# Vision transformer layer: patch embedding, windowed attention, top-two expert feed-forward

A Trainium2 kernel in raw Bass, and a series of changes to it. Each change is traced through the code, then its result is given.

The kernel cuts 12608 tokens into 53 blocks of 240 and runs them through a software pipeline: each engine executes its own `body(t)` for 62 rounds and works in one round on several blocks at different stages. The tensor engine forms embeddings, projections, scores, router and expert products in PSUM banks such as `near`, `far` and `token_bank`. The vector and scalar engines normalise, split values into fp16 high and low parts, apply the softmax and copy out of PSUM, while the Pool engine scatters rows by expert and adds finished rows to `out`. From round 53 on, expert batches of 384 rows run beside the last attention blocks, each with six up-projection chunks followed by gelu, a down product and scatter-adds. Only counting semaphores order the engines, and ring buffers are reused once a wait shows that their last reader has finished.

## The inputs

The reference program's inputs, by name, type and shape:

~~~text
x: float32 [64, 3, 224, 224]
L0_tok_W: float32 [192, 768]
L0_tok_b: float32 [192]
L0_tok_class_token: float32 [1, 192]
L0_tok_pos_embed: float32 [197, 192]
L0_attn_w_qkv: float32 [192, 576]
L0_attn_w_proj: float32 [192, 192]
L0_attn_b_proj: float32 [192]
L0_ffn_router_w: float32 [8, 192]
L0_ffn_w1: float32 [8, 192, 768]
L0_ffn_b1: float32 [8, 768]
L0_ffn_w2: float32 [8, 768, 192]
L0_ffn_b2: float32 [8, 192]
~~~

## The kernel

This version passes the check below. Parts that the changes do not touch are left out, as marked.

~~~python
from contextlib import ExitStack
import numpy as np
import concourse.bass as bass
from concourse import mybir
F32 = mybir.dt.float32
F16 = mybir.dt.float16
BF16 = mybir.dt.bfloat16
U16 = mybir.dt.uint16
U32 = mybir.dt.uint32
I32 = mybir.dt.int32
ALU = mybir.AluOpType
ACT = mybir.ActivationFunctionType
AX = mybir.AxisListType
IMGS, CHANS, SIDE, NPATCH = 64, 3, 224, 14
PATCH = SIDE // NPATCH
SEQ = NPATCH * NPATCH + 1
D = 192
DIN = CHANS * PATCH * PATCH
KIN = DIN // 128
HEADS, DH = 12, 16
REACH = 6
TOKENS = IMGS * SEQ
WINDOWS, QUERIES, KEYS = 8, 30, 42
TRIO, QUADS = 3, 4
VKEYS, VCOLS = TRIO * KEYS, HEADS * (DH + 1)
SPAN = WINDOWS * QUERIES
ROWS = SPAN // 2
BLOCKS = -(-TOKENS // SPAN)
GROUPS = -(-BLOCKS // 2)
KEY_WIDTH = SPAN + 2 * REACH
H_RING, QK_RING, RING = 6, 3, 4
TAB_PARTS, TAB_ROWS = 110, 440
assert QUERIES + 2 * REACH == KEYS and TRIO * QUADS == HEADS and TAB_ROWS >= SEQ - 1 + SPAN
EXPERTS, FF = 8, 768
MF = FF // 128
WS = 64.0
EPS = 1e-5
MASKED = -1e30
CHOSEN = 2
NUMBER_AT = 2 * D
WEIGHT_AT = NUMBER_AT + 2
PAYLOAD = WEIGHT_AT + 2 * EXPERTS
BATCH = 384
PARTS = BATCH // 128
UPS = 4
REGION = TOKENS + BATCH
SPARE = EXPERTS * REGION
BATCHES = (CHOSEN * TOKENS + EXPERTS * (BATCH - 1)) // BATCH
HEAD = 11
EARLY_GROUP, EARLY_AT = 20, 51
EARLY_BLOCKS = 2 * (EARLY_GROUP + 1)
TWO_FROM, WIDE_FROM = 4, 9
LATE = BATCHES - HEAD
EARLY_STEPS, TABLE_STEPS = 23, 42
# ... lines 55 to 57 left out
THIRD_UP, THIRD_SHIFT = 171, 9
assert PARTS == 3 and all(n * THIRD_UP >> THIRD_SHIFT == n // 3 for n in range((TOKENS + BATCH) // 128 + 1))
STEPS, COUNTS_READ = 26, 13
PART_AT = (0, 5, 11, COUNTS_READ, STEPS)
STACK = [list(range(128)), list(range(128, 192)) + list(range(64)), list(range(64, 192))]
PRODUCTS = [(0, 0, 0), (1, 1, 0), (2, 2, 0), (0, 0, 1), (1, 1, 1)]
def need(eng, sem, value):
    if not isinstance(value, int) or value > 0:
        eng.wait_ge(sem, value)
# ... lines 67 to 69 left out
def pipeline(eng, body):
    for t in range(BLOCKS + 9):
        body(t)
def runs(t, behind):
    return behind <= t < BLOCKS + behind
def tile_rows(block, n):
    return max(0, min(ROWS, TOKENS - SPAN * block - ROWS * n))
def groups(t, behind):
    return (t - behind) // 2, (t - behind) % 2 == 0 and runs(t, behind)
PIECES = 3
PIECE_AT = [4, 5, 6, *range(9, BLOCKS, 2)][:PIECES * EXPERTS]
# ... lines 81 to 90 left out
def vit_tower(nc, xt, w_embed, bias_tab, pos, w_qk, w_v, w_p, b_p, router, w1, b1, w2, b2,
              ident, band, above, numbers, token_no, fill, region_at, base_at, out):
    sorted_dram = nc.dram_tensor("sorted_scratch", (SPARE + BATCH, PAYLOAD), U16).ap()
    v_handle = nc.dram_tensor("v_scratch", (BLOCKS * SPAN + 2 * REACH, VCOLS), F32)
    v_dram = v_handle.ap()
    tab_dram = nc.dram_tensor("tab_scratch", (TAB_ROWS, D), F32).ap()
    with ExitStack() as ctx:
        def sb(name, shape, dt):
            return ctx.enter_context(nc.sbuf_tensor(name, shape, dt))
        def pb(name, shape, dt):
            return ctx.enter_context(nc.psum_tensor(name, shape, dt))
        def sem(name):
            return ctx.enter_context(nc.semaphore(name))
# ... lines 104 to 211 left out
        counts = mixed[0:ROWS, 2 * VCOLS:2 * VCOLS + 5 * EXPERTS].rearrange("p (n e) -> p n e", e=EXPERTS)
        names = ("first_in rows_in tab_set tab_out load_c zero_mem pad_set weights embedded h1_set stats1 aggr1 rstd1 normed1 hi1 lo1 turned1 xT_set qk_done "
                 "qk_hi_set qk_main qk_lo_set k_diag_set v_done v_set v_out v_in norm_done o_hi_set "
                 "max_set scored shifted exp_set prob_turned p_set "
                 "o_lo_set o_turned oT_set proj_done h2_set stats2 aggr2 rstd2 normed2 hi2 lo2 den_set "
                 "pv_done var1 var2 setup1 setup2 turned2 xT2_set routed logit_set step weighed marks_set counted staged split_hi split_lo h2_out "
                 "numbers_in zeros_out fill_in filled end_set table_step b1_in up_done gelu_done hi_done lo_done down_done y_set biased meta_set memory carried").split()
        s = {n: sem(n) for n in names}
        s_patch = [sem(f"patches_in{k}") for k in range(2)]
        s_tab = [sem(f"tab_in{k}") for k in range(2)]
        s_band = [sem(f"band_in{k}") for k in range(2)]
        s_sent = [sem(f"sent{k}") for k in range(RING)]
        s_rows = [sem(f"rows_in{k}") for k in range(4)]
        s_xT = [sem(f"xT_in{k}") for k in range(4)]
        s_added = [sem(f"added{k}") for k in range(2)]
        SENT, ADDED = 16 * 2 * CHOSEN, 16 * PARTS
        KDMA, VDMA = 16 * HEADS, 16 * TRIO
# ... lines 229 to 239 left out
        def last(u, back=0):
            return isinstance(u, int) and u >= BATCHES - 1 - back
        def nth_load(block):
            return 16 * (block // 2 + 1)
# ... lines 244 to 358 left out
        def _(pool):
# ... lines 360 to 371 left out
            pool.memset(k_diag[:], 0.0).then_inc(s["zero_mem"], 1)
            pool.memset(carrier[:], 0.0).then_inc(s["memory"], 1)
            def add_rows(u, k, p):
                pool.wait_ge(s["y_set"], u + 1)
                need(pool, s_added[1 - k % 2], ADDED * (2 * p + (k + 1) // 2))
                need(pool, s["carried"], u)
                if isinstance(u, int) and u == 0:
                    pool.wait_ge(s["memory"], 1)
                pool.tensor_tensor(carrier[:, 1:2], carrier[:, 0:1], carrier[:, 0:1], ALU.mult).then_inc(s["carried"], 1)
                for n in range(PARTS):
                    pool.indirect_dma_start(out=out, out_offset=bass.IndirectOffsetOnAxis(ap=token[k][:, n:n + 1], axis=0),
                                            in_=y[k % 2][:, n, :], in_offset=None, compute_op=ALU.add).then_inc(s_added[k % 2], 16)
            def rsqrt(mv, rs, number, n_th):
                pool.wait_ge(s["aggr" + number], n_th)
# ... lines 386 to 388 left out
                pool.tensor_tensor(rs[:], mv[:, :, 1], half_pow[0:ROWS, :], ALU.pow).then_inc(s["rstd" + number], 1)
            def scatter(block, n):
                ring, rows = block // 2 % (RING // 2), tile_rows(block, n)
                for j in range(CHOSEN):
                    at = place[ring][0:rows, 2 * (block % 2) + n, j:j + 1]
                    pool.indirect_dma_start(out=sorted_dram, out_offset=bass.IndirectOffsetOnAxis(ap=at, axis=0),
                                            in_=payload[0:rows, 2 * (block % RING) + n, :], in_offset=None).then_inc(s_sent[block % RING], 16)
            def body(t):
                f, c, d, b = t, t - 4, t - 5, t - 6
                if t > BLOCKS and runs(t, 9):
                    scatter(t - 9, 1)
                if runs(t, 6):
                    pool.wait_ge(s["hi2"], b + 1)
                    at = 2 * (b % RING)
                    dst = payload[:, at:at + 2, :].bitcast(F16)
                    pool.tensor_tensor(dst[:, :, D:2 * D], xn2[:], dst[:, :, 0:D], ALU.subtract).then_inc(s["lo2"], 1)
                if t > BLOCKS + 1:
                    u = t - BLOCKS - 2
                    if u == 0:
                        pool.wait_ge(s["h2_out"], 16 * EARLY_BLOCKS)
                        pool.wait_ge(s["zeros_out"], 16)
                    add_rows(u, u % 4, u // 4)
                if t >= BLOCKS:
# ... lines 412 to 417 left out
                if runs(t, 0):
                    pool.wait_ge(s["hi1"], f + 1)
                    need(pool, s["turned1"], f)
                    pool.tensor_tensor(xs1[:, :, D:], xn1[:], xs1[:, :, 0:D], ALU.subtract).then_inc(s["lo1"], 1)
                if t < BLOCKS and runs(t, 5):
                    rsqrt(mv2, rs2, "2", d + 1)
# ... lines 424 to 435 left out
            for k in range(2):
                pool.wait_ge(s_added[k], ADDED * ((BATCHES + 1 - k) // 2))
        @block.scalar
        def _(act):
# ... lines 440 to 443 left out
            for name, w in weights32.items():
                act.mul(weights16[name][0][:], w, WS).then_inc(s["weights"], 1)
            act.wait_ge(s["setup1"], 32)
            for row in (0, 32):
                act.mul(bp[row:row + 1, :], bp32[row:row + 1, :], WS).then_inc(s["weights"], 1)
            def pieces(bank):
                return bank[:].bitcast(F16)[:, 0:6 * ROWS].rearrange("p (n c r) -> p n c r", n=2, c=3)
            def gelu(u, k, m):
                if m == 0:
                    if isinstance(u, int) and u == 0:
                        act.wait_ge(s["table_step"], EARLY_STEPS)
                    act.wait_ge(s["meta_set"], u + 1)
                act.wait_ge(s["up_done"], MF * u + m + 1)
                need(act, s["lo_done"], MF // 2 * (u - 1) + m // 2 + 1)
                act.activation(act_out[:, m, :], bank_of(u, m), ACT.Gelu, bias=bias[k % 2][:, m:m + 1], scale=1.0 / WS).then_inc(s["gelu_done"], 1)
            def body(t):
                f, g, a, c, d, b = t, t - 1, t - 3, t - 4, t - 5, t - 6
                v = t - BLOCKS
                def early(*chunks):
                    for m in chunks:
                        if v >= 0:
                            gelu(v, v % 4, m)
# ... lines 466 to 473 left out
                if runs(t, 3) and a < BLOCKS - 3:
                    if a == 0:
                        act.wait_ge(s["zeros_out"], 16)
                    act.wait_ge(s["qk_lo_set"], min(a + 2, BLOCKS))
                    need(act, s["scored"], 2 * a)
                    for h in range(8, HEADS):
                        act.dma_start(*key_halves(h, a)).then_inc(s["k_diag_set"], 16)
                def exponentials():
                    act.wait_ge(s["shifted"], 2 * (c + 1))
                    act.activation(flat, flat, ACT.Exp, scale=DH ** -0.5 / (WS * WS)).then_inc(s["exp_set"], 1)
                def high_routed():
                    act.wait_ge(s["normed2"], b + 1)
                    need(act, s_sent[b % RING], SENT * (b // RING))
                    at = 2 * (b % RING)
                    act.copy(payload[:, at:at + 2, 0:D].bitcast(F16), xn2[:]).then_inc(s["hi2"], 1)
                grp, due = groups(t, 8)
                def second_share():
                    act.wait_ge(s["step"], STEPS * grp + PART_AT[1] + 2)
                    act.activation(ratio[:], second[:], ACT.Exp).then_inc(s["weighed"], 1)
                def features():
                    act.wait_ge(s["turned1"], g + 1)
                    need(act, s["v_done"], g)
                    act.copy(xT1.rearrange("p c (n r) -> p n c r", n=2), pieces(token_bank)).then_inc(s["xT_set"], 1)
                def attended():
                    act.wait_ge(s["o_turned"], d + 1)
                    need(act, s["proj_done"], d)
                    act.copy(oT[:].rearrange("p c (x q) -> p c x q", q=QUERIES),
                             far[:].bitcast(F16)[:, 0:6 * 128].rearrange("p (c x r) -> p c x r", c=3, r=32)[:, :, :, 0:QUERIES]).then_inc(s["oT_set"], 1)
                def routed_features():
                    act.wait_ge(s["turned2"], b + 1)
                    need(act, s["routed"], b)
                    act.copy(xT2[:].rearrange("p n c r -> p (n c r)"), token_bank[:].bitcast(F16)[:, 0:6 * ROWS]).then_inc(s["xT2_set"], 1)
                def probabilities():
                    need(act, s["pv_done"], c)
                    for n in range(2):
                        act.wait_ge(s["prob_turned"], 2 * c + n + 1)
                        act.copy(pT[:, n].rearrange("p m q -> p (m q)"), scores[0:VKEYS, n, :]).then_inc(s["p_set"], 1)
                if v < 0:
                    if runs(t, 4):
                        exponentials()
                    if runs(t, 6):
                        high_routed()
                    if due:
                        second_share()
                    if runs(t, 1):
                        features()
                    if runs(t, 5):
                        attended()
                    if runs(t, 6):
                        routed_features()
                    if runs(t, 4):
                        probabilities()
                else:
                    if runs(t, 1):
                        features()
                    if runs(t, 5):
                        attended()
                    early(1)
                    if runs(t, 4):
                        exponentials()
                    if due:
                        second_share()
                    if runs(t, 6):
                        high_routed()
                    early(2)
                    if runs(t, 4):
                        probabilities()
                    if runs(t, 6):
                        routed_features()
                    early(3)
                if runs(t, 6):
                    act.wait_ge(s["routed"], b + 1)
                    if b % 2 == 0:
                        need(act, s["marks_set"], b // 2)
                    at = 2 * (b % 2)
                    act.mul(logit[:, at:at + 2, :], far[0:ROWS, 0:2 * EXPERTS].rearrange("p (n e) -> p n e", n=2), 1.0 / WS)\
                       .then_inc(s["logit_set"], 1)
                if runs(t, 1):
                    act.wait_ge(s["qk_done"], g + 1)
                    need(act, s["scored"], 2 * (g - 2))
                    act.copy(qk16[g % QK_RING][:, :, 0, REACH:REACH + SPAN], qk[:, 0:3, 0:SPAN]).then_inc(s["qk_hi_set"], 1)
                    act.wait_ge(s["v_done"], g + 1)
                    need(act, s["v_out"], 16 * g)
                    if t == 1:
                        act.wait_ge(s["zero_mem"], 2)
                    act.copy(v_rows[:, :, :, 0:DH], token_bank[0:ROWS, 0:2 * D].rearrange("p (n x e) -> p n x e", n=2, e=DH)).then_inc(s["v_set"], 1)
                early(4, 5)
                if runs(t, 0):
                    act.wait_ge(s["normed1"], f + 1)
                    need(act, s["turned1"], f)
                    act.copy(xs1[:, :, 0:D], xn1[:]).then_inc(s["hi1"], 1)
                if runs(t, 5):
                    act.wait_ge(s["h2_set"], d + 1)
                    at = SPAN * d
                    if d < BLOCKS - 1:
                        act.dma_start(out[at:at + SPAN, :].rearrange("(n p) c -> p n c", n=2), h2[:]).then_inc(s["h2_out"], 16)
                    else:
                        for n in range(2):
                            rows = tile_rows(d, n)
                            act.dma_start(out[at + ROWS * n:at + ROWS * n + rows, :], h2[0:rows, n, :]).then_inc(s["h2_out"], 16)
                if piece == 0:
                    act.wait_ge(s["staged"], 32 * (e + 1))
                    act.mul(w1s[0][:, e, 0, :], stage1[:, 0, :], WS).then_inc(s["split_hi"], 1)
                if piece == 1:
                    act.mul(w1s[0][:, e, 1:3, :], stage1[:, 1:3, :], WS).then_inc(s["split_hi"], 1)
# ... lines 579 to 595 left out
        def _(dve):
            dve.wait_ge(s["rows_in"], 32)
            dve.tensor_tensor(bias_rows, bias_rows, pos_rows, ALU.add).then_inc(s["tab_set"], 1)
            def statistics(h, st, mv, number, n_th):
                need(dve, s["rstd" + number], n_th - 1)
                for n in range(2):
                    ins = dve.bn_stats(st[:, n, :], h[:, n, :])
                ins.then_inc(s["stats" + number], 1)
                need_apart(dve, s["stats" + number], n_th, (s["rows_in"], 32))
                for n in range(2):
                    ins = dve.bn_aggr(mv[:, n, :], st[:, n, :])
                ins.then_inc(s["aggr" + number], 1)
            def normalise(h, mv, rs, xn, number, n_th):
                dve.wait_ge(s["rstd" + number], n_th)
                need(dve, s["lo" + number], n_th - 1)
                for n in range(2):
                    ins = dve.tensor_scalar(xn[:, n, :], h[:, n, :], mv[:, n, 0:1], rs[:, n:n + 1], ALU.subtract, ALU.mult)
                ins.then_inc(s["normed" + number], 1)
            def over_experts(x):
                return x[:].unsqueeze(2).to_broadcast(T8)
            def route_steps(grp, part):
                gk, ring, tiles = grp % 2, grp % (RING // 2), 2 * min(2, BLOCKS - 2 * grp)
                count = [PART_AT[part]]
                def then(ins):
                    count[0] += 1
                    ins.then_inc(s["step"], 1)
                    dve.wait_ge(s["step"], STEPS * grp + count[0])
                def choose(j):
                    then(dve.tensor_reduce(best[:], tmp[:], AX.X, ALU.max))
                    then(dve.tensor_tensor(chosen[j][:], tmp[:], over_experts(best), ALU.is_equal))
                ranks = rank[:].unsqueeze(1).to_broadcast(T8)
                if part == 0:
                    dve.wait_ge(s["logit_set"], min(2 * grp + 2, BLOCKS))
                    then(dve.tensor_reduce(top[:], logit[:], AX.X, ALU.max))
                    then(dve.tensor_tensor(logit[:], logit[:], over_experts(top), ALU.subtract))
                    then(dve.scalar_tensor_tensor(out=tmp[:], in0=logit[:], scalar=0.0, in1=ranks, op0=ALU.is_ge, op1=ALU.mult))
                    choose(0)
                if part == 1:
                    then(dve.scalar_tensor_tensor(out=logit[:], in0=chosen[0][:], scalar=MASKED, in1=logit[:], op0=ALU.mult, op1=ALU.add))
                    then(dve.tensor_reduce(second[:], logit[:], AX.X, ALU.max))
                    then(dve.tensor_tensor(tmp[:], logit[:], over_experts(second), ALU.is_ge))
                    then(dve.tensor_tensor(tmp[:], tmp[:], ranks, ALU.mult))
                    choose(1)
                    dve.tensor_tensor(marks[:], chosen[0][:], chosen[1][:], ALU.add).then_inc(s["marks_set"], 1)
                if part == 2:
                    dve.wait_ge(s["counted"], grp + 1)
                    old, new = region_end[gk], region_end[1 - gk]
                    then(dve.tensor_tensor(tmp[:], counts[:, 0:4, :], old[0:ROWS, :].unsqueeze(1).to_broadcast(T8), ALU.add))
                    then(dve.tensor_tensor(new[0:ROWS, :], counts[:, 4, :], old[0:ROWS, :], ALU.add))
                if part == 3:
                    for j in range(CHOSEN):
                        then(dve.tensor_tensor(scaled[j][:], chosen[j][:], tmp[:], ALU.mult))
                        then(dve.tensor_reduce(place_f[:, :, j], scaled[j][:], AX.X, ALU.add))
                    then(dve.tensor_scalar(place[ring][:, 0:tiles], place_f[:, 0:tiles], 0.0, None, ALU.add))
                    dve.wait_ge(s["weighed"], grp + 1)
                    then(dve.tensor_scalar(best[:], ratio[:], 1.0, None, ALU.add))
                    then(dve.reciprocal(best[:], best[:]))
                    then(dve.tensor_tensor(ratio[:], ratio[:], best[:], ALU.mult))
                    for j, share in enumerate((best, ratio)):
                        then(dve.scalar_tensor_tensor(out=scaled[j][:], in0=chosen[j][:], scalar=1.0, in1=over_experts(share),
                                                      op0=ALU.mult, op1=ALU.mult))
                    mine = payload[:, 4 * ring:4 * ring + tiles, :]
                    then(dve.tensor_tensor(mine[:, :, WEIGHT_AT:PAYLOAD].bitcast(F32), scaled[0][:, 0:tiles], scaled[1][:, 0:tiles], ALU.add))
                    then(dve.tensor_scalar(mine[:, :, NUMBER_AT:WEIGHT_AT].bitcast(U32).rearrange("p n c -> p (n c)"), token_at[:, 0:tiles], 0.0, None, ALU.add))
                    then(dve.tensor_scalar(token_at[:], token_at[:], 2.0 * SPAN, None, ALU.add))
                assert count[0] == PART_AT[part + 1], count[0]
# ... lines 662 to 670 left out
            def count_batches(space, ends, rounding, starts, slots):
                (_, _, *prefix, _, _, count, count_i), cleared = table_parts(space, slots)
                count_i = count_i.bitcast(I32)
                then(dve.memset(cleared, 0.0))
                then(dve.tensor_tensor(count, ends, starts[:, 0:EXPERTS], ALU.subtract))
                then(dve.tensor_scalar(count_i, count, float(rounding), None, ALU.add))
                then(dve.tensor_scalar(count_i, count_i, 7, None, ALU.logical_shift_right))
                then(dve.tensor_scalar(count_i, count_i, float(THIRD_UP), None, ALU.mult))
                then(dve.tensor_scalar(count_i, count_i, THIRD_SHIFT, None, ALU.logical_shift_right))
                then(dve.tensor_copy(prefix[0][:, EXPERTS:], count_i))
                for n in range(3):
                    then(dve.tensor_tensor(prefix[n + 1][:, EXPERTS:], prefix[n][:, EXPERTS:], prefix[n][:, EXPERTS - 2 ** n:2 * EXPERTS - 2 ** n], ALU.add))
            def list_batches(space, starts, first_slot, slots):
                MAP = [1, slots, EXPERTS + 1]
                (begun, total, *prefix, spare, first, _, _), _ = table_parts(space, slots)
                begun = begun.rearrange("p (b e) -> p b e", e=EXPERTS + 1)
                begins = prefix[3][:, EXPERTS - 1:]
                then(dve.scalar_tensor_tensor(out=first[:, 1:], in0=begins, scalar=-float(BATCH), in1=starts, op0=ALU.mult, op1=ALU.add))
                step_up = spare[:, 0:EXPERTS + 1]
                then(dve.tensor_tensor(step_up, first[:, 1:], first[:, 0:EXPERTS + 1], ALU.subtract))
                each = number[:, 0:slots]
                then(dve.tensor_tensor(begun, each.unsqueeze(2).to_broadcast(MAP), begins.unsqueeze(1).to_broadcast(MAP), ALU.is_ge))
                then(dve.tensor_reduce(total, begun[:, :, 1:EXPERTS], AX.X, ALU.add))
                then(dve.tensor_scalar(batch_expert[:, first_slot:first_slot + slots], total, 0.0, None, ALU.add))
                then(dve.tensor_tensor(begun, begun, step_up.unsqueeze(1).to_broadcast(MAP), ALU.mult))
                then(dve.tensor_reduce(total, begun, AX.X, ALU.add))
                then(dve.scalar_tensor_tensor(out=total, in0=each, scalar=float(BATCH), in1=total, op0=ALU.mult, op1=ALU.add))
                then(dve.tensor_scalar(batch_row[:, first_slot:first_slot + slots], total, float(SPARE), None, ALU.min))
                return begins, prefix[0][:, EXPERTS:], spare
            def count_early():
                dve.wait_ge(s["numbers_in"], 32)
                count_batches(table_space[0], region_end[(EARLY_GROUP + 1) % 2][0:1, :], 0, base[0], HEAD)
# ... lines 703 to 710 left out
            def meta(u, k, p):
                e = expert_of(dve, u)
                dve.wait_ge(s_rows[k], 32 * (p + 1))
                need(dve, s["gelu_done"], MF * (u - 1))
                dve.tensor_scalar(bias[k % 2][:], b1s[:, bass.ds(e, 1), :].rearrange("p a m -> p (a m)"), 0.0, None, ALU.add)
                dve.tensor_scalar(weight[k][:], rows[k][:, :, WEIGHT_AT - NUMBER_AT:].bitcast(F32)[:, :, bass.ds(e, 1)].rearrange("p n a -> p (n a)"),
                                  0.0, None, ALU.add)
                dve.tensor_copy(token[k][:], rows[k][:, :, 0:WEIGHT_AT - NUMBER_AT].bitcast(U32).rearrange("p n a -> p (n a)"))\
                   .then_inc(s["meta_set"], 1)
            def split(u, k, j):
                m = slice(2 * j, 2 * j + 2)
                dve.wait_ge(s["gelu_done"], MF * u + 2 * j + 2)
                need(dve, s["down_done"], u - 1)
                dve.tensor_copy(g_hi[k % 2][:, m, :], act_out[:, m, :]).then_inc(s["hi_done"], 1)
                dve.wait_ge(s["hi_done"], MF // 2 * u + j + 1)
                dve.tensor_tensor(g_lo[k % 2][:, m, :], act_out[:, m, :], g_hi[k % 2][:, m, :], ALU.subtract).then_inc(s["lo_done"], 1)
            WIDE = [128, PARTS, D]
            def add_bias(u, k):
                dve.wait_ge(s["down_done"], u + 1)
                dve.scalar_tensor_tensor(out=y[k % 2], in0=down, scalar=1.0 / WS, in1=bias2[k].unsqueeze(1).to_broadcast(WIDE), op0=ALU.mult, op1=ALU.add)\
                   .then_inc(s["biased"], 1)
            def weigh(u, k):
                dve.wait_ge(s["biased"], u + 1)
                dve.tensor_tensor(y[k % 2], y[k % 2], weight[k][:].unsqueeze(2).to_broadcast(WIDE), ALU.mult).then_inc(s["y_set"], 1)
            def finish(u, k, p):
                need(dve, s_added[k % 2], ADDED * (2 * p + k // 2))
                if not last(u, 1):
                    meta(u + 2, (k + 2) % 4, p + (k + 2) // 4)
                add_bias(u, k)
                weigh(u, k)
            def body(t):
                f, g, a, c, d, b = t, t - 1, t - 3, t - 4, t - 5, t - 6
                grp_0, due_0 = groups(t, 7)
                grp, due = groups(t, 8)
                v = t - BLOCKS
                if t == BLOCKS + 8:
                    count_batches(table_space[1], region_end[GROUPS % 2][0:1, :], BATCH - 1, base[1], LATE)
                    list_batches(table_space[1], base[1], HEAD, LATE)
                    assert steps[0] == TABLE_STEPS, steps[0]
                if runs(t, 6):
                    normalise(h2, mv2, rs2, xn2, "2", b + 1)
                if v == 0:
                    dve.wait_ge(s["b1_in"], 16)
                    meta(0, 0, 0)
                if due:
                    route_steps(grp, 1)
                if v >= 0:
                    split(v, v % 4, 0)
                if runs(t, 0):
                    dve.wait_ge(s["embedded"], f + 1)
                    dve.wait_ge(s_tab[f % 2], nth_load(f))
                    dve.tensor_tensor(h1[f % H_RING][:], near[0:ROWS, 0:2 * D].rearrange("p (n c) -> p n c", n=2), tab[f % 2][:],
                                      ALU.add).then_inc(s["h1_set"], 1)
                    dve.wait_ge(s["h1_set"], f + 1)
                    statistics(h1[f % H_RING], st1, mv1, "1", f + 1)
                if runs(t, 0):
                    normalise(h1[f % H_RING], mv1, rs1, xn1, "1", f + 1)
                if t == 0:
                    for n, name in enumerate(weights32):
                        dve.wait_ge(s["weights"], n + 1)
                        hi, lo = weights16[name]
                        dve.scalar_tensor_tensor(out=lo[:], in0=weights32[name][:, 0:2, :], scalar=WS, in1=hi[:, 0:2, :],
                                                 op0=ALU.mult, op1=ALU.subtract)
# ... lines 774 to 776 left out
                if due:
                    route_steps(grp, 2)
                    route_steps(grp, 3)
                    if grp == GROUPS - 1:
                        dve.tensor_copy(end_i, region_end[GROUPS % 2][0:1, :]).then_inc(s["end_set"], 1)
                if v >= 0:
                    split(v, v % 4, 1)
                if t == EARLY_AT - 2:
                    count_early()
                if t == EARLY_AT:
                    list_early()
                e, piece = expert_piece(t)
                if e is not None:
                    dve.wait_ge(s["split_hi"], PIECES * e + piece + 1)
                    if piece == 2:
                        ins = dve.scalar_tensor_tensor(out=w2s[1][:, e], in0=stage2[:], scalar=WS, in1=w2s[0][:, e], op0=ALU.mult, op1=ALU.subtract)
                    else:
                        ins = dve.scalar_tensor_tensor(out=w1s[1][:, e, piece, :], in0=stage1[:, piece, :], scalar=WS, in1=w1s[0][:, e, piece, :],
                                                       op0=ALU.mult, op1=ALU.subtract)
                    ins.then_inc(s["split_lo"], 1)
                if due_0:
                    route_steps(grp_0, 0)
                if runs(t, 1):
                    dve.wait_ge(s["qk_hi_set"], g + 1)
                    new, old = qk16[g % QK_RING], qk16[(g - 1) % QK_RING]
                    dve.tensor_tensor(new[:, :, 1, REACH:REACH + SPAN], qk[:, 0:3, 0:SPAN], new[:, :, 0, REACH:REACH + SPAN],
                                      ALU.subtract).then_inc(s["qk_main"], 1)
# ... lines 804 to 810 left out
                if runs(t, 5):
                    dve.wait_ge(s["proj_done"], d + 1)
                    need(dve, s["h2_out"], 16 * d)
                    dve.scalar_tensor_tensor(out=h2[:].rearrange("p n c -> p (n c)"), in0=far[0:ROWS, 0:2 * D], scalar=1.0 / WS,
                                             in1=h1[d % H_RING][:].rearrange("p n c -> p (n c)"), op0=ALU.mult, op1=ALU.add).then_inc(s["h2_set"], 1)
                    dve.wait_ge(s["h2_set"], d + 1)
                    statistics(h2, st2, mv2, "2", d + 1)
                if v > 0:
                    if v == 2:
                        dve.wait_ge(s["v_out"], 16 * BLOCKS)
                        dve.wait_ge(s["v_done"], BLOCKS)
                    need(dve, s_added[(v - 1) % 2], ADDED * ((v - 1) // 2))
                    add_bias(v - 1, (v - 1) % 4)
                if runs(t, 4):
                    dve.wait_ge(s["pv_done"], c + 1)
                    o = mixed[:, 0:2 * VCOLS].rearrange("p (n h e) -> p n h e", n=2, h=HEADS)
                    dve.reciprocal(rden[:], o[:, :, :, DH]).then_inc(s["den_set"], 1)
                    dve.wait_ge(s["den_set"], c + 1)
                    need(dve, s["o_lo_set"], c)
# ... lines 830 to 840 left out
                    for n in range(2):
                        dve.wait_ge(s["max_set"], 2 * a + n + 1)
                        dve.tensor_tensor(prob[:, n], scores[:, n, 0:HEADS * KEYS].rearrange("p (h c) -> p h c", c=KEYS),
                                          mx[:, n].unsqueeze(2).to_broadcast([128, HEADS, KEYS]), ALU.subtract).then_inc(s["shifted"], 1)
                if v > 0:
                    weigh(v - 1, (v - 1) % 4)
            pipeline(dve, body)
            for u in range(WIDE_FROM - 1, HEAD):
                for j in range(MF // 2):
                    split(u + 1, (u + 1) % 4, j)
                finish(u, u % 4, u // 4)
            def late(u, k, p):
                if not last(u):
# ... lines 854 to 858 left out
        def _(pe):
            def turn(src, dst, place):
                rows = src.shape[0]
                for n in range(2):
                    for c in range(3):
                        at = place(n, c)
                        ins = pe.transpose(dst[:, at:at + rows], src[:, n, 128 * c:128 * c + 128], ident16[0:rows, 0:rows])
                return ins
            def up_chunk(u, k, p, e, m):
                if m == 0:
                    pe.wait_ge(s_xT[k], 16 * (p + 1))
                if not isinstance(u, int) or u > WIDE_FROM:
                    pe.wait_ge(s["gelu_done"], MF * (u - 1) + m + 1)
                elif u == 0 and m == 0:
                    pe.wait_ge(s["h1_set"], BLOCKS)
                elif u < TWO_FROM or (u, m) == (TWO_FROM, 0):
                    pe.wait_ge(s["gelu_done"], MF * u + m)
                elif u < WIDE_FROM:
                    if (u, m) == (TWO_FROM, 1):
                        pe.wait_ge(s["p_set"], 2 * BLOCKS)
                    pe.wait_ge(s["gelu_done"], MF * u + m - 1)
                elif m == 0:
                    pe.wait_ge(s["gelu_done"], MF * u)
                elif m == 3:
                    pe.wait_ge(s["xT2_set"], BLOCKS)
                elif m == 4:
                    pe.wait_ge(s["logit_set"], BLOCKS)
                    pe.wait_ge(s["h2_set"], BLOCKS)
                elif m == 5:
                    pe.wait_ge(s["norm_done"], BLOCKS)
                    pe.wait_ge(s["step"], STEPS * (GROUPS - 1) + COUNTS_READ)
                for j, (c, w, h) in enumerate(PRODUCTS):
                    ins = pe.matmul(bank_of(u, m), w1s[h][:, bass.ds(e, 1), w, 128 * m:128 * m + 128].rearrange("p a c -> p (a c)"),
                                    xT[k][:, c, :], start=(j == 0), stop=(j == len(PRODUCTS) - 1))
                ins.then_inc(s["up_done"], 1)
            def down_part(u, k, e, i):
                if i == 0:
                    pe.wait_ge(s["lo_done"], MF // 2 * u + 2)
                    need(pe, s["biased"], u)
                if i == 1:
# ... lines 899 to 908 left out
            def body(t):
                f, g, a, c, d, b = t, t - 1, t - 3, t - 4, t - 5, t - 6
                v = t - BLOCKS
                if v == 0:
                    pe.wait_ge(s["table_step"], EARLY_STEPS)
                if v >= 0:
                    of_up = expert_of(pe, v)
                if v > 0:
                    of_down = expert_of(pe, v - 1)
                def early(*chunks):
                    for m in chunks:
                        if v >= 0:
                            up_chunk(v, v % 4, v // 4, of_up, m)
                        if v > 0:
                            if v == 1 and m == 0:
                                pe.wait_ge(s["qk_main"], BLOCKS)
                            down_part(v - 1, (v - 1) % 4, of_down, m)
# ... lines 926 to 929 left out
                    pe.wait_ge(s["setup2"], 2)
                def embed(n):
                    for x in range(KIN):
                        ins = pe.matmul(near[0:ROWS, n * D:n * D + D], patches[f % 2][:, x, n * ROWS:n * ROWS + ROWS],
                                        we[:, x, :], start=(x == 0), stop=(x == KIN - 1))
                    return ins
                if runs(t, 0):
                    pe.wait_ge(s_patch[f % 2], nth_load(f))
                    need(pe, s["h1_set"], f)
                    embed(0)
                    embed(1).then_inc(s["embedded"], 1)
                grp, counted = groups(t, 8)
                early(0)
                if runs(t, 1):
                    pe.wait_ge(s["lo1"], g + 1)
                    need(pe, s["v_set"], g)
                    turn(xs1, token_bank[:].bitcast(F16), lambda n, c: (3 * n + c) * ROWS).then_inc(s["turned1"], 1)
                if runs(t, 5):
                    pe.wait_ge(s["o_lo_set"], d + 1)
                    need(pe, s["h2_set"], d)
                    turn(os_, far[:].bitcast(F16), lambda n, c: (2 * c + n) * 128).then_inc(s["o_turned"], 1)
                early(1)
                if v > 0:
# ... lines 953 to 972 left out
                if runs(t, 6):
# ... lines 974 to 976 left out
                    else:
                        pe.wait_ge(s["v_set"], BLOCKS)
                        pe.wait_ge(s["xT2_set"], b)
                    slot_of = 2 * (b % RING)
# ... lines 981 to 984 left out
                    need(pe, s["qk_main"], g)
                    for j in range(3):
                        for i, (x, w, half) in enumerate(PRODUCTS):
                            ins = pe.matmul(qk[:, j, 0:SPAN], wqk[half][:, w, 128 * j:128 * j + 128], xT1[:, x, :],
                                            start=(i == 0), stop=(i == len(PRODUCTS) - 1))
                    ins.then_inc(s["qk_done"], 1)
                early(3)
                if runs(t, 6):
                    pe.wait_ge(s["xT2_set"], b + 1)
                    if runs(t, 5):
                        pe.wait_ge(s["oT_set"], d + 1)
                    else:
                        pe.wait_ge(s["h2_set"], BLOCKS)
                    for n in range(2):
                        for j, (x, w, half) in enumerate(PRODUCTS):
                            ins = pe.matmul(far[0:ROWS, n * EXPERTS:(n + 1) * EXPERTS], xT2[:, n, x, :], wr[half][:, w, :],
                                            start=(j == 0), stop=(j == len(PRODUCTS) - 1))
                    ins.then_inc(s["routed"], 1)
                if runs(t, 1):
                    for n in range(2):
                        for j, (x, w, half) in enumerate(PRODUCTS):
                            ins = pe.matmul(token_bank[0:ROWS, n * D:n * D + D], xT1[:, x, n * ROWS:n * ROWS + ROWS], wv[half][:, w, :],
                                            start=(j == 0), stop=(j == len(PRODUCTS) - 1))
                    ins.then_inc(s["v_done"], 1)
                early(4)
                if runs(t, 5):
                    pe.wait_ge(s["oT_set"], d + 1)
                    if runs(t, 6):
                        pe.wait_ge(s["logit_set"], b + 1)
                    for n in range(2):
                        dst = far[0:ROWS, n * D:n * D + D]
                        pe.matmul(dst, ones16[:, 0:ROWS], bp[:], start=True, stop=False)
                        for j, (x, w, half) in enumerate(PRODUCTS):
                            ins = pe.matmul(dst, oT[:, x, n * ROWS:n * ROWS + ROWS], wp[half][:, w, :], start=False, stop=(j == len(PRODUCTS) - 1))
                    ins.then_inc(s["proj_done"], 1)
                early(5)
                if runs(t, 4):
                    pe.wait_ge(s["p_set"], 2 * (c + 1))
                    pe.wait_ge(s["v_in"], VDMA * (c + 1))
                    need(pe, s["norm_done"], c)
                    if counted:
                        pe.wait_ge(s["step"], STEPS * grp + COUNTS_READ)
                    for n in range(2):
                        for m in range(QUADS):
                            for w in range(4):
                                at = n * VCOLS + m * TRIO * (DH + 1)
                                values = v_diag[:, 4 * n + w, :].rearrange("p (r m e) -> p r m e", r=TRIO, m=QUADS)[:, :, m, :]
                                ins = pe.matmul(mixed[32 * w:32 * w + 32, at:at + TRIO * (DH + 1)].rearrange("p (r e) -> p r e", r=TRIO),
                                                pT[:, n, m, 32 * w:32 * w + 32], values, start=True, stop=True)
                    ins.then_inc(s["pv_done"], 1)
                if runs(t, 3):
                    pe.wait_ge(s["k_diag_set"], KDMA * (a + 1))
                    pe.wait_ge(s_band[a % 2], nth_load(a))
                    for n in range(2):
                        pe.matmul(scores[:, n, 0:HEADS * KEYS].rearrange("p (h c) -> p h c", c=KEYS), identb[:],
                                  band16[a % 2][:, n, :].bitcast(BF16).unsqueeze(1).to_broadcast([128, HEADS, KEYS]), start=True, stop=False)
                    for n in range(2):
# ... lines 1042 to 1079 left out
    def repeated(a):
        return np.asarray(a)[np.arange(TAB_ROWS) % SEQ].reshape(TAB_PARTS, -1)
# ... lines 1082 to 1121 left out
def kernel(**inputs):
# ... lines 1123 to 1126 left out
    for name, a in lay_out(**inputs).items():
        a = np.ascontiguousarray(a)
        arrays[f"in_{name}"] = a
        args[name] = nc.dram_tensor(f"in_{name}", a.shape, mybir.dt.from_np(a.dtype), kind="ExternalInput").ap()
    args["out"] = nc.dram_tensor("out_0", (TOKENS + BATCH, D), F32, kind="ExternalOutput").ap()
# ... lines 1132 to 1135 left out
~~~

## The check

Each version is built for the chip and then run in the instruction-level simulator with its race detector on. The run must end, and the outputs must be finite and agree with the reference within bounds. A version can fail by a data race (a PSUM bank conflict among them), a semaphore race, a deadlock, NaN or inf, wrong values, a read of memory that it has not written, or a refusal by the build. The simulator fills memory that was never written with NaN and refuses most reads of bytes that still belong to an earlier tile.

## Change 1, to the kernel above

This one passes the check and is taken as given; a later change starts from it.

~~~diff
--- before.py
+++ after.py
@@ -546,7 +546,7 @@
                     if b % 2 == 0:
                         need(act, s["marks_set"], b // 2)
                     at = 2 * (b % 2)
-                    act.mul(logit[:, at:at + 2, :], far[0:ROWS, 0:2 * EXPERTS].rearrange("p (n e) -> p n e", n=2), 1.0 / WS)\
+                    act.mul(logit[:, at:at + 2, :], (near if t < BLOCKS else far)[0:ROWS, 0:2 * EXPERTS].rearrange("p (n e) -> p n e", n=2), 1.0 / WS)\
                        .then_inc(s["logit_set"], 1)
                 if runs(t, 1):
                     act.wait_ge(s["qk_done"], g + 1)
@@ -763,8 +763,6 @@
                                       ALU.add).then_inc(s["h1_set"], 1)
                     dve.wait_ge(s["h1_set"], f + 1)
                     statistics(h1[f % H_RING], st1, mv1, "1", f + 1)
-                if runs(t, 0):
-                    normalise(h1[f % H_RING], mv1, rs1, xn1, "1", f + 1)
                 if t == 0:
                     for n, name in enumerate(weights32):
                         dve.wait_ge(s["weights"], n + 1)
@@ -794,6 +792,8 @@
                         ins = dve.scalar_tensor_tensor(out=w1s[1][:, e, piece, :], in0=stage1[:, piece, :], scalar=WS, in1=w1s[0][:, e, piece, :],
                                                        op0=ALU.mult, op1=ALU.subtract)
                     ins.then_inc(s["split_lo"], 1)
+                if runs(t, 0):
+                    normalise(h1[f % H_RING], mv1, rs1, xn1, "1", f + 1)
                 if due_0:
                     route_steps(grp_0, 0)
                 if runs(t, 1):
@@ -871,6 +871,7 @@
                     pe.wait_ge(s["gelu_done"], MF * (u - 1) + m + 1)
                 elif u == 0 and m == 0:
                     pe.wait_ge(s["h1_set"], BLOCKS)
+                    pe.wait_ge(s["logit_set"], BLOCKS - 6)
                 elif u < TWO_FROM or (u, m) == (TWO_FROM, 0):
                     pe.wait_ge(s["gelu_done"], MF * u + m)
                 elif u < WIDE_FROM:
@@ -936,6 +937,7 @@
                 if runs(t, 0):
                     pe.wait_ge(s_patch[f % 2], nth_load(f))
                     need(pe, s["h1_set"], f)
+                    need(pe, s["logit_set"], t - 6)
                     embed(0)
                     embed(1).then_inc(s["embedded"], 1)
                 grp, counted = groups(t, 8)
@@ -991,13 +993,15 @@
                 early(3)
                 if runs(t, 6):
                     pe.wait_ge(s["xT2_set"], b + 1)
-                    if runs(t, 5):
+                    if t < BLOCKS:
+                        pe.wait_ge(s["h1_set"], t + 1)
+                    elif runs(t, 5):
                         pe.wait_ge(s["oT_set"], d + 1)
                     else:
                         pe.wait_ge(s["h2_set"], BLOCKS)
                     for n in range(2):
                         for j, (x, w, half) in enumerate(PRODUCTS):
-                            ins = pe.matmul(far[0:ROWS, n * EXPERTS:(n + 1) * EXPERTS], xT2[:, n, x, :], wr[half][:, w, :],
+                            ins = pe.matmul((near if t < BLOCKS else far)[0:ROWS, n * EXPERTS:(n + 1) * EXPERTS], xT2[:, n, x, :], wr[half][:, w, :],
                                             start=(j == 0), stop=(j == len(PRODUCTS) - 1))
                     ins.then_inc(s["routed"], 1)
                 if runs(t, 1):
@@ -1009,7 +1013,7 @@
                 early(4)
                 if runs(t, 5):
                     pe.wait_ge(s["oT_set"], d + 1)
-                    if runs(t, 6):
+                    if t >= BLOCKS:
                         pe.wait_ge(s["logit_set"], b + 1)
                     for n in range(2):
                         dst = far[0:ROWS, n * D:n * D + D]
~~~

## Change 2, to the kernel above

~~~diff
--- before.py
+++ after.py
@@ -988,7 +988,7 @@
                             ins = pe.matmul(qk[:, j, 0:SPAN], wqk[half][:, w, 128 * j:128 * j + 128], xT1[:, x, :],
                                             start=(i == 0), stop=(i == len(PRODUCTS) - 1))
                     ins.then_inc(s["qk_done"], 1)
-                early(3)
+                early(1 if v == 0 else 3)
                 if runs(t, 6):
                     pe.wait_ge(s["xT2_set"], b + 1)
                     if runs(t, 5):
@@ -1006,7 +1006,7 @@
                             ins = pe.matmul(token_bank[0:ROWS, n * D:n * D + D], xT1[:, x, n * ROWS:n * ROWS + ROWS], wv[half][:, w, :],
                                             start=(j == 0), stop=(j == len(PRODUCTS) - 1))
                     ins.then_inc(s["v_done"], 1)
-                early(4)
+                early(*((2, 3) if v == 0 else (4,)))
                 if runs(t, 5):
                     pe.wait_ge(s["oT_set"], d + 1)
                     if runs(t, 6):
@@ -1017,7 +1017,7 @@
                         for j, (x, w, half) in enumerate(PRODUCTS):
                             ins = pe.matmul(dst, oT[:, x, n * ROWS:n * ROWS + ROWS], wp[half][:, w, :], start=False, stop=(j == len(PRODUCTS) - 1))
                     ins.then_inc(s["proj_done"], 1)
-                early(5)
+                early(4 if v == 0 else 5)
                 if runs(t, 4):
                     pe.wait_ge(s["p_set"], 2 * (c + 1))
                     pe.wait_ge(s["v_in"], VDMA * (c + 1))
@@ -1032,6 +1032,8 @@
                                 ins = pe.matmul(mixed[32 * w:32 * w + 32, at:at + TRIO * (DH + 1)].rearrange("p (r e) -> p r e", r=TRIO),
                                                 pT[:, n, m, 32 * w:32 * w + 32], values, start=True, stop=True)
                     ins.then_inc(s["pv_done"], 1)
+                if v == 0:
+                    early(5)
                 if runs(t, 3):
                     pe.wait_ge(s["k_diag_set"], KDMA * (a + 1))
                     pe.wait_ge(s_band[a % 2], nth_load(a))
~~~

At `v == 0` the tensor engine's three later `early` calls take chunk 1, then 2 and 3, then 4, and a new call issues chunk 5 after the `pv_done` products. Two things are to be checked: whether the tensor engine's wait on `xT2_set` can be met given the gelu chunks that precede `routed_features`, and whether `up_done` rises exactly once for each chunk of batch 0.

In round 53 the scalar engine calls `early(2)` ahead of `routed_features()`, and its gelu of chunk 2 waits for `up_done` at 3. The tensor engine's `pe.wait_ge(s["xT2_set"], b + 1)` stands behind `early(0)`, `early(1)` and `early(1 if v == 0 else 3)`. Those calls alone raise `up_done` to 3, so the gelu chunks do not keep that wait from being met.

`MF` is 6, but the printed calls now issue chunks 0, 1, 1, 2, 3, 4, 5. The kernel's count of six also places a chunk 2 call between `early(1)` and `early(3)`, which the diff keeps. Chunk 0 of batch 0 waits for `h1_set` at 53, the last embedding read of `near`, and each later chunk m waits for `gelu_done` at m, so batch 0 uses that one bank.

After chunk 2, the repeated chunk 1 waits only for `gelu_done` at 1, already met, and overwrites `near`. The scalar engine's chunk 2 gelu may be reading `near` then; its end is `gelu_done` 3, first awaited by chunk 3. The Trainium skill's "PSUM — Partial Sum Buffer" says such accesses are not arbitrated. The surplus `up_done` counts are a second fault, reached later.

Verdict: it fails with a data race.

Result: the version failed with a data race.

~~~text
PsumBankConflict: PSUM bank conflict (core 0): PE WRITE(near) and the earlier Activation READ(near) both use PSUM bank 0, partitions 0-31, and nothing orders them: the earlier instruction is Activation instruction #921 and engine PE is only synchronized with Activation instructions through #920. Two engines may not access one 2048-byte PSUM bank within the same 32-partition quadrant at the same time, reads included and whether or not their bytes overlap (here partitions 0-127 on Activation and 0-127 on PE): the bank is one single-ported RAM per partition and the hardware does not arbitrate. On trn2 the NEFF runs to completion and NRT reports TRAINIUM_NC_ERROR_TYPE_PSUM_COLLISION (NRT_EXEC_COMPLETED_WITH_ERR, code 1004), a colliding read can return corrupted data and a colliding Activation or DVE write is mostly dropped; measured for every pairing of a PE write, an Activation read or write and a DVE read or write in one block, clean across quadrants and across banks. Order the two with a semaphore wait, or put them on different banks. (neuron-cc's scheduler fences such pairs, in a pass concourse does not run; Tile serializes the accesses to each PSUM bank.)
[cut]
~~~

## Change 3, to the kernel above

~~~diff
--- before.py
+++ after.py
@@ -523,21 +523,28 @@
                         routed_features()
                     if runs(t, 4):
                         probabilities()
+                elif v == 0:
+                    features()
+                    attended()
+                    exponentials()
+                    high_routed()
+                    early(0)
+                    probabilities()
+                    routed_features()
+                    early(1)
                 else:
-                    if runs(t, 1):
-                        features()
                     if runs(t, 5):
                         attended()
                     early(1)
                     if runs(t, 4):
                         exponentials()
-                    if due:
-                        second_share()
                     if runs(t, 6):
                         high_routed()
                     early(2)
                     if runs(t, 4):
                         probabilities()
+                    if due:
+                        second_share()
                     if runs(t, 6):
                         routed_features()
                     early(3)
@@ -548,6 +555,8 @@
                     at = 2 * (b % 2)
                     act.mul(logit[:, at:at + 2, :], far[0:ROWS, 0:2 * EXPERTS].rearrange("p (n e) -> p n e", n=2), 1.0 / WS)\
                        .then_inc(s["logit_set"], 1)
+                if v == 0:
+                    early(2)
                 if runs(t, 1):
                     act.wait_ge(s["qk_done"], g + 1)
                     need(act, s["scored"], 2 * (g - 2))
~~~

The scalar engine gets its own order of stages and gelu chunks for `v == 0`, and in later rounds `second_share` moves behind `probabilities`. Two things are to be checked: whether the scalar engine's calls at `v == 0` run each of chunks 0 to 5 exactly once, and whether `weighed` can be raised after the `prob_turned` waits without the vector engine's wait in `route_steps` closing a cycle.

At `v == 0` the printed scalar calls are `early(0)`, `early(1)`, `early(2)` and `early(4, 5)`. The kernel already needs a chunk 0 gelu ahead of its `early(1)`: that call waits for `up_done` at 2, while the tensor engine's chunk 1 waits for `gelu_done` at 1. The diff removes no such call, so chunk 0 runs twice and chunk 3 never.

The second gelu rewrites `act_out[:, 0, :]`. It waits for `table_step`, `meta_set` at 1 and `up_done` at 1, all true for the first; its `lo_done` value, 3 * (0 - 1) + 0 + 1 = -2, is skipped by `need`. Between the two, the scalar engine waits for nothing that follows the first gelu's `gelu_done`, so the two writes are unordered. The repeat also lets `split` pass `gelu_done` at 2 without chunk 1. Missing chunk 3 is a second fault, later in the program.

In round 53 `due` is false, since 45 is odd. From round 54, `second_share` needs steps of part 1, ahead of part 3's `weighed` wait, and block c's `shifted` counts come from vector round t - 1. The break is the repeated write.

Verdict: it fails with a data race.

Result: the version failed with a data race.

~~~text
RaceCondition: Single-core race (core 0)
WRITE(stage1) without proper synchronization with prior op WRITE(stage1) which is Activation instruction #915, but this WRITE is only synchronized with Activation instructions through #914.
Prior Instruction I-6123 : ACT Activation wait:S[up_done]>=1 out=[dt.float32@stage1_set:[[2304, 128], [1, 384]]] in=[dt.float32@near_set:[[512, 128], [1, 384]], dt.float32@bias0_set:[[6, 128], [1, 1]], 0.015625, 0] func=ActivationFunctionType.Gelu  update:S[gelu_done]++1
Current Instruction I-6138 : ACT Activation wait:S[up_done]>=1 out=[dt.float32@stage1_set:[[2304, 128], [1, 384]]] in=[dt.float32@near_set:[[512, 128], [1, 384]], dt.float32@bias0_set:[[6, 128], [1, 1]], 0.015625, 0] func=ActivationFunctionType.Gelu  update:S[gelu_done]++1
~~~

## Change 4, on top of change 1

~~~diff
--- before.py
+++ after.py
@@ -934,18 +934,17 @@
                         ins = pe.matmul(near[0:ROWS, n * D:n * D + D], patches[f % 2][:, x, n * ROWS:n * ROWS + ROWS],
                                         we[:, x, :], start=(x == 0), stop=(x == KIN - 1))
                     return ins
+                if runs(t, 1):
+                    pe.wait_ge(s["lo1"], g + 1)
+                    need(pe, s["v_set"], g)
+                    turn(xs1, token_bank[:].bitcast(F16), lambda n, c: (3 * n + c) * ROWS).then_inc(s["turned1"], 1)
                 if runs(t, 0):
                     pe.wait_ge(s_patch[f % 2], nth_load(f))
                     need(pe, s["h1_set"], f)
-                    need(pe, s["logit_set"], t - 6)
                     embed(0)
                     embed(1).then_inc(s["embedded"], 1)
                 grp, counted = groups(t, 8)
                 early(0)
-                if runs(t, 1):
-                    pe.wait_ge(s["lo1"], g + 1)
-                    need(pe, s["v_set"], g)
-                    turn(xs1, token_bank[:].bitcast(F16), lambda n, c: (3 * n + c) * ROWS).then_inc(s["turned1"], 1)
                 if runs(t, 5):
                     pe.wait_ge(s["o_lo_set"], d + 1)
                     need(pe, s["h2_set"], d)
~~~

The transposes of `xs1` into `token_bank` now precede `embed` in the tensor engine's round, and the `logit_set` wait before `embed` is removed. Two things are to be checked: whether the remaining waits on `lo1` and `v_set` order `embed` behind the scalar engine's read of `near` into `logit`, and whether `lo1` can reach `g + 1` without the `embedded` step that now follows it.

Take a round t from 7 to 52. `near` last held the router product of block t - 7, which the scalar engine reads with `act.mul` into `logit` in its round t - 1. Later in that round it issues the copies that raise `v_set` to t - 1 and `hi1` to t. The Trainium skill's "PSUM — Partial Sum Buffer" calls the ScalarE queue strict FIFO, so both counts stand behind the read. The moved block waits for `v_set` at g = t - 1 and for `lo1` at t, which Pool raises after `hi1` at t. `embed` follows these waits, and `need(pe, s["h1_set"], f)` still covers the vector engine's read. Chunk 0 of batch 0 keeps its wait for `logit_set` at 47.

`lo1` at t comes from Pool round t - 1, through `hi1` at t and `normed1` at t. That `normalise` works on block t - 1, whose `h1` needs `embedded` at t, raised by tensor round t - 1. Round t's `embed` raises `embedded` to t + 1, awaited by vector round t. In round 0 no turn precedes `embed`, so the chain starts.

Verdict: it passes the check.

Result: the version passed the check.
